# A change to a kernel

A Trainium2 kernel in Tile. Each change is traced through the code before it is run; then its result is given, and at the end why.

## The inputs

From the reference program:

~~~python
kernel_name = 'mk_gps_d1_gnn_r8_a1f707'
~~~

The reference program's inputs, by name, type and shape:

~~~text
x: float32 [1250, 512]
src: int32 [40000]
dst: int32 [40000]
edge_attr_20: float32 [40000, 20]
edge_attr_3: float32 [40000, 3]
edge_weight: float32 [40000]
L0_gnn_W_in2f_s: float32 [128, 128]
L0_gnn_W_in2f_v: float32 [128, 128]
L0_gnn_Wf1: float32 [20, 128]
L0_gnn_bf1: float32 [128]
L0_gnn_Wf2: float32 [128, 768]
L0_gnn_bf2: float32 [768]
L0_gnn_W1_s: float32 [256, 128]
L0_gnn_W1_v: float32 [256, 128]
L0_gnn_W2_s: float32 [128, 128]
L0_gnn_W2_v: float32 [128, 128]
L0_mix_Wq: float32 [512, 512]
L0_mix_bq: float32 [512]
L0_mix_Wk: float32 [512, 512]
L0_mix_bk: float32 [512]
L0_mix_Wv: float32 [512, 512]
L0_mix_bv: float32 [512]
L0_mix_Wo: float32 [512, 512]
L0_mix_bo: float32 [512]
L0_mix_gamma: float32 [512]
L0_mix_beta: float32 [512]
L0_ffn_router_w: float32 [8, 512]
L0_ffn_w_gate: float32 [8, 512, 1024]
L0_ffn_w_up: float32 [8, 512, 1024]
L0_ffn_w_down: float32 [8, 1024, 512]
~~~

## The kernel

This version passes the check below. Parts that the changes do not touch are left out, as marked.

~~~python
import math
from contextlib import ExitStack
import concourse.bass as bass
import concourse.tile as tile
from concourse import mybir
from concourse.masks import make_identity
from concourse.ap import dram_disjoint_views
from concourse._compat import with_exitstack
F32 = mybir.dt.float32
F32R = mybir.dt.float32r
BF16 = mybir.dt.bfloat16
F16 = mybir.dt.float16
I32 = mybir.dt.int32
AF = mybir.ActivationFunctionType
OP = mybir.AluOpType
AX = mybir.AxisListType
PSUM = bass.MemoryType.PSUM
DRAM = bass.MemoryType.DRAM
P = 128
N = 1250
D = 512
C = 128
E = 40000
NT = (N + P - 1) // P
NCH = (E + P - 1) // P
GC = 4
GL = 8
LE = GL * P
# ... lines 29 to 33 left out
RS = 39 * P
MW = 8 * 128 + 16
RBF = 20
NH = 8
NE = 8
# ... lines 39 to 41 left out
NS = NE * SB
LN_EPS = 1e-5
# ... lines 44 to 48 left out
def rows(t):
    return min(P, N - t * P)
@with_exitstack
def gps_layer(ctx: ExitStack, tc: tile.TileContext, a, out):
    nc = tc.nc
    V, S, T, G = nc.vector, nc.scalar, nc.tensor, nc.gpsimd
    consts = ctx.enter_context(tc.tile_pool(name="consts", bufs=1))
    dram = ctx.enter_context(tc.tile_pool(name="dram", bufs=1, space=DRAM))
    def row_bcast(pool, name, width):
        t = pool.tile([P, width], F32, name=name + "_b")
        nc.sync.dma_start(t, bass.AP(tensor=a[name].tensor, offset=a[name].offset,
                                     ap=[[0, P], [1, width]]))
        return t
    x = consts.tile([P, NT, D], F32, name="x")
    S.preload_act_table_set("natural_log_exp_and_others")
    ident = consts.tile([P, P], F32, name="ident")
    make_identity(nc, ident)
    jp = consts.tile([P, P], I32, name="jp")
    G.iota(jp, pattern=[[1, P]], base=0, channel_multiplier=-1)
    lower = consts.tile([P, P], F32, name="lower")
    V.tensor_scalar(lower, jp, 0.0, None, op0=OP.is_lt)
    trash_i = consts.tile([P, 1], I32, name="trash_i")
    G.iota(trash_i, pattern=[[0, 1]], base=N, channel_multiplier=1)
    trash = consts.tile([P, 1], F32, name="trash")
    V.tensor_copy(trash, trash_i)
    place = consts.tile([P, 1], F32, name="place")
    V.tensor_scalar(place, trash, -float(N), None, op0=OP.add)
# ... lines 76 to 78 left out
    V.tensor_scalar(trash1, trash, 1.0, None, op0=OP.add)
    num_i = consts.tile([P, P], I32, name="num_i")
    G.iota(num_i, pattern=[[1, P]], base=0, channel_multiplier=0)
    num = consts.tile([P, P], F32, name="num")
    V.tensor_copy(num, num_i)
    before = consts.tile([P, P], BF16, name="before")
    V.tensor_scalar(before, jp, 0.0, None, op0=OP.is_gt)
    ones_b = consts.tile([P, P], BF16, name="ones_b")
    V.memset(ones_b, 1.0)
    first_i = consts.tile([P, NE], I32, name="first_i")
    G.iota(first_i, pattern=[[SB * P, NE]], base=0, channel_multiplier=0)
    first_slot = consts.tile([P, NE], F32, name="first_slot")
    V.tensor_copy(first_slot, first_i)
    e_i = consts.tile([P, NE], I32, name="e_i")
    G.iota(e_i, pattern=[[-1, NE]], base=NE, channel_multiplier=0)
    e_rank = consts.tile([P, NE], F32, name="e_rank")
    V.tensor_copy(e_rank, e_i)
    zd = dram.tile([N, D], F32, name="zd")
    table = dram.tile([N, D], F32, name="table")
    tab3 = dram.tile([3, N, D], BF16, name="tab3")
    sums = dram.tile([RS, MW], F32, name="sums")
# ... lines 100 to 103 left out
    to_d = dram.tile([P, NCH], F16, name="to_d")
    yb_d = dram.tile([9, NCH * P], BF16, name="yb_d")
    def rsqrt(pool, r, v, width, n=P):
        y = pool.tile([P, width], F32, name="rs_y")
        S.activation(y[:n], v, AF.Ln)
        S.activation(y[:n], y[:n], AF.Exp, scale=-0.5)
        h = pool.tile([P, width], F32, name="rs_h")
        V.tensor_mul(h[:n], y[:n], y[:n])
        V.tensor_mul(h[:n], h[:n], v)
        V.tensor_scalar(h[:n], h[:n], -0.5, 1.5, op0=OP.mult, op1=OP.add)
        V.tensor_mul(r, y[:n], h[:n])
    def norm_stats(pool, src):
        mv = pool.tile([P, NT, 2], F32, name="mv")
        V.memset(mv, 1.0)
        for t in range(NT):
            n = rows(t)
            st = pool.tile([P, 6], F32, name="bnst", bufs=3)
            V.bn_stats(st[:n], src[:n, t, :])
            V.bn_aggr(mv[:n, t, :], st[:n])
        ve = pool.tile([P, NT], F32, name="ve")
        V.tensor_scalar(ve, mv[:, :, 1], LN_EPS, None, op0=OP.add)
        r = pool.tile([P, NT], F32, name="rstd")
        rsqrt(pool, r, ve, NT)
        return mv, r
    def normed(dst, src, mv, r, t):
        n = rows(t)
        V.tensor_scalar(dst, src, mv[:n, t, 0:1], r[:n, t:t + 1],
                        op0=OP.subtract, op1=OP.mult)
    def softplus_shifted(pool, dst, src, n, w, bias=None, scale=1.0):
        b = 0.0 if bias is None else bias
        u = pool.tile([P, w], F32, name="sp_u")
        S.activation(u[:, :n], src, AF.Abs, bias=b, scale=scale)
        S.activation(u[:, :n], u[:, :n], AF.Exp, scale=-1.0)
        S.activation(u[:, :n], u[:, :n], AF.Ln, bias=one, scale=1.0)
        r = pool.tile([P, w], F32, name="sp_r")
        if bias is None:
            V.tensor_scalar(r[:, :n], src, scale, 0.0, op0=OP.mult, op1=OP.max)
        else:
            V.tensor_scalar(r[:, :n], src, bias, 0.0, op0=OP.add, op1=OP.max)
        return lambda: V.scalar_tensor_tensor(dst, u[:, :n], -LOG2, r[:, :n],
                                              op0=OP.add, op1=OP.add)
    ep = ExitStack()
    epool = ep.enter_context(tc.tile_pool(name="epool", bufs=1))
    ry0 = epool.tile([P, NCH], F32, name="ry0")
    yc = epool.tile([P, NCH, 3], F32, name="yc")
    to_f = epool.tile([P, NCH], F32, name="to_f")
    row_i = epool.tile([P, NCH], I32, name="row_i")
# ... lines 151 to 214 stand in the diff
            k = 0
            for l, r_ in PASSES:
# ... lines 217 to 401 stand in the diff
            near = pt_.tile([P, NCH], F32, name="near")
            V.tensor_scalar(near, cnt[:, :, 0], 2.0, None, op0=OP.is_equal)
            V.tensor_mul(two, two, near)
            V.tensor_add(near, cnt[:, :, 2], cnt[:, :, 3])
            V.scalar_tensor_tensor(near, near, 0.5, two, op0=OP.is_gt, op1=OP.mult)
            V.tensor_sub(two, two, near)
            many = pt_.tile([P, NCH], BF16, name="many")
            V.scalar_tensor_tensor(many, cnt[:, :, 0], 2.5, near, op0=OP.is_gt, op1=OP.add)
            pm = ps1.tile([P, NCH], F32, name="ps")
            T.matmul(pm, before, many, start=True, stop=True)
            pt = ps1.tile([P, NCH], F32, name="ps")
            T.matmul(pt, ones_b, many, start=True, stop=True)
            run = [pt_.tile([P, NCH], F32, name=f"run{k}") for k in range(2)]
            V.tensor_copy(run[0], pt)
            k, d = 0, 1
            while d < NCH:
                V.tensor_copy(run[1 - k][:, :d], run[k][:, :d])
                V.tensor_add(run[1 - k][:, d:], run[k][:, d:], run[k][:, :NCH - d])
                k, d = 1 - k, 2 * d
            slot = pt_.tile([P, NCH], F32, name="slot")
            V.tensor_sub(slot, run[k], pt)
            V.tensor_add(slot, slot, pm)
            mx = pt_.tile([P, 1], F32, name="mx")
            V.tensor_scalar(mx, run[k][:, NCH - 1:], OV + 0.5, None, op0=OP.is_gt)
            bsum = pt_.tile([P, 1], F32, name="bsum")
            V.tensor_add(bsum, bad[:, 0:1], bad[:, 1:2])
            V.tensor_add(bsum, bsum, mx)
            bb = pt_.tile([P, 1], BF16, name="bb")
            V.tensor_copy(bb, bsum)
            pb = ps1.tile([P, 1], F32, name="ps")
            T.matmul(pb, ones_b, bb, start=True, stop=True)
            V.tensor_copy(bad_i, pb[0:1, :])
            own = pt_.tile([P, NCH], F32, name="own")
            own_i = pt_.tile([P, 2, NCH], I32, name="own_i")
            nc.sync.dma_start(own_i, bass.AP(tensor=a["base"].tensor, offset=a["base"].offset,
                                             ap=[[0, P], [1, 2 * NCH]]))
            base = pt_.tile([P, 2, NCH], F32, name="base")
            V.tensor_copy(base, own_i)
            V.tensor_add(own, to_f, base[:, 0])
            V.tensor_mul(two, two, base[:, 1])
            V.tensor_add(own, own, two)
            fits, spare = two, near
            V.tensor_scalar(fits, slot, OV - 0.5, None, op0=OP.is_lt)
            V.tensor_scalar(spare, base[:, 0], trash, None, op0=OP.add)
            V.scalar_tensor_tensor(slot, slot, float(RO), spare, op0=OP.add, op1=OP.subtract)
            V.tensor_mul(slot, slot, fits)
            V.tensor_add(slot, slot, spare)
# ... lines 449 to 562 stand in the diff
        p2w = p2x.enter_context(tc.tile_pool(name="p2w", bufs=2))
        w1r = p2.tile([96, C], F32, name="w1r")
        V.memset(w1r, 0.0)
        for o in (0, 32, 64):
            nc.sync.dma_start(w1r[o:o + RBF, :], a["Wf1"])
            if o != 32:
                nc.sync.dma_start(w1r[o + RBF:o + RBF + 1, :], a["bf1"])
        w1s = p2.tile([96, C], F32R, name="w1s")
        V.tensor_copy(w1s, w1r)
        V.tensor_sub(w1s[64:96], w1r[64:96], w1s[64:96].bitcast(F32))
        stack = []
        for k in range(3):
            st = p2.tile([96, LE], F32R, name=f"st{k}")
            V.memset(st.bitcast(F32), 1.0)
            stack.append(st)
        w2r = p2.tile([P, 4 * C], F32, name="w2r")
# ... lines 579 to 591 left out
        wn_i = p2.tile([P, 1], I32, name="wn_i")
# ... lines 593 to 602 left out
        def load_group(g):
            lo = g * LE
            w = min(LE, NCH * P - lo)
            st = stack[g % 3]
            for o, d in ((0, f_hi), (32, f_lo), (64, f_hi)):
                nc.sync.dma_start(st[o:o + RBF, :w].bitcast(F32), d[:, lo:lo + w])
            rb = p2w.tile([W3, LE], BF16, name="rb", bufs=3)
            nc.sync.dma_start(rb[:, :w], bass.AP(tensor=rel_d.tensor, offset=rel_d.offset + lo,
                                                 ap=[[0, W3], [1, w]]))
            yr = p2w.tile([9, LE], BF16, name="yr", bufs=3)
            nc.sync.dma_start(yr[:, :w], yb_d[:, lo:lo + w])
            j = nc.values_load(jb_i[0:1, g:g + 1], engines=[mybir.EngineType.SP],
                               min_val=0, max_val=N - WN,
                               skip_runtime_bounds_check_because="it is clamped to that above")
            t3 = p2w.tile([W3, D], BF16, name="t3", bufs=3)
            tv = p2w.tile([W3, C], F32, name="tv", bufs=3)
            for k in range(3):
                nc.sync.dma_start(t3[k * WN:(k + 1) * WN, :], tab3[k, bass.ds(j, WN), :])
                nc.sync.dma_start(tv[k * WN:(k + 1) * WN, :],
                                  table[bass.ds(j, WN), (k + 1) * C:(k + 2) * C])
            groups[g] = (st, rb, yr, t3, tv)
        def hots_start(g):
            _, rb, _, _, _ = groups[g]
# ... lines 626 to 641 left out
        def hots_b(hg):
# ... lines 643 to 645 left out
            V.tensor_mul(hb[:, o:o + w], ha[:, o:o + w], pyb.pop(hg)[:W3, :w])
        def hidden_units(hg):
            st, o = groups[hg // 2][0], (hg % 2) * GC * P
            w = half_w(hg)
            ph = ps2.tile([P, GC * P], F32, name="ph", bufs=1)
            T.matmul(ph[:, :w], w1s, st[:, o:o + w], start=True, stop=True)
            u = p2w.tile([P, GC * P], F32, name="u")
            S.activation(u[:, :w], ph[:, :w], AF.Abs)
            yield
            h = p2w.tile([P, GC * P], F32, name="h")
            V.tensor_scalar(h[:, :w], ph[:, :w], 0.0, None, op0=OP.max)
            S.activation(u[:, :w], u[:, :w], AF.Exp, scale=-1.0)
            yield
            S.activation(u[:, :w], u[:, :w], AF.Ln, bias=half, scale=0.5)
            yield
            G.tensor_add(h[:, :w], h[:, :w], u[:, :w])
            yield
            yield
            hs = p2w.tile([P, 2, GC * P], F32R, name="hs", bufs=4)
            S.copy(hs[:, 0, :w], h[:, :w])
            yield
            V.tensor_sub(hs[:, 1, :w], h[:, :w], hs[:, 0, :w].bitcast(F32))
            hidden[hg] = hs
        def products(c):
            hg, k = divmod(c, GC)
            g = hg // 2
            cols = slice(k * P, (k + 1) * P)
            eo = slice((c % GL) * P, (c % GL + 1) * P)
# ... lines 674 to 676 left out
            T.matmul(pwf, ones_r[0:64], b2s, start=True, stop=False)
            for x_, y_ in ((1, 0), (0, 1), (0, 0)):
                T.matmul(pwf, hs[:, x_, cols], w2s[:, y_], start=False, stop=(x_ + y_ == 0))
            filt[c] = pw
            pg = ps2.tile([P, 4, C], F32, name="pg")
            _, _, _, t3, tv = groups[g]
# ... lines 683 to 690 left out
                dotp[hg] = ps2.tile([P, GC, C], F32, name="pd")
# ... lines 692 to 695 left out
        def scale(c):
# ... lines 697 to 699 left out
        def messages(c):
            w, pg, pd = scaled.pop(c), took.pop(c), dotp[c // GC]
# ... lines 702 to 758 left out
        pl = p2x.enter_context(tc.tile_pool(name="pl", bufs=2))
        def add_first(o, idc, k, dst):
            px = ps2.tile([P, P], F32, name="ph", bufs=1)
# ... lines 762 to 794 left out
        with tc.If(bad_v > 0):
# ... lines 796 to 799 left out
            fr = pl.tile([RBF + 1, P], F32, name="fr_s")
# ... lines 801 to 844 left out
    with tc.tile_pool(name="p3", bufs=1) as p3, \
            tc.tile_pool(name="p3w", bufs=2) as p3w, \
            tc.tile_pool(name="ps3", bufs=8, space=PSUM) as ps3:
# ... lines 848 to 854 left out
        for t in range(NT):
# ... lines 856 to 864 left out
            for hf in range(2):
                pt = ps3.tile([P, 4, P], F32, name="ps")
# ... lines 867 to 869 left out
            p1t = ps3.tile([P, 4, P], F32, name="ps")
# ... lines 871 to 878 left out
            po = ps3.tile([P, 4, C], F32, name="ps")
# ... lines 880 to 885 left out
    with tc.tile_pool(name="p4", bufs=1) as p4, \
            tc.tile_pool(name="p4w", bufs=2) as p4w, \
            tc.tile_pool(name="ps4", bufs=8, space=PSUM) as ps4:
# ... lines 889 to 895 left out
        mv, r = norm_stats(p4w, x)
        for t in range(NT):
# ... lines 898 to 902 left out
            pt = ps4.tile([P, 4, P], F32, name="ps")
            for j in range(4):
                T.transpose(pt[:, j, :n], z[:n, j * P:(j + 1) * P], ident[:n, :n])
            zT = p4w.tile([P, 4, P], F32, name="zT")
            S.copy(zT[:, :, :n], pt[:, :, :n])
            pl = ps4.tile([P, NE], F32, name="ps")
# ... lines 909 to 915 left out
        G.iota(dmy_i, pattern=[[P, NT]], base=1, channel_multiplier=1)
# ... lines 917 to 919 left out
        V.tensor_scalar(valid, tok, float(N), None, op0=OP.is_le)
        oh = p4.tile([P, 2, NT, NE], F32, name="oh")
        def best(l, k):
            top = p4.tile([P, NT], F32, name=f"top{k}")
            V.tensor_reduce(top, l, AX.X, OP.max)
            eq = p4.tile(shape, F32, name=f"eq{k}")
# ... lines 926 to 946 left out
        pos = ps4.tile([P, NT + 1, NE], F32, name="ps")
        T.matmul(pos, before, mb, start=True, stop=False)
# ... lines 949 to 954 left out
        cnt = p4.tile([1, NE], F32, name="cnt")
# ... lines 956 to 963 left out
        V.tensor_scalar(si, si, 7, None, op0=OP.arith_shift_right)
# ... lines 965 to 970 left out
        with tc.tile_pool(name="p4t", bufs=1) as p4t:
# ... lines 972 to 986 left out
            pid = ps4.tile([P, NS], F32, name="ps")
            for i in range(2 * NT):
                T.matmul(pid, at_row[:, i, :], id_blk[:, i, :], start=(i == 0), stop=(i == 2 * NT - 1))
            pwt = ps4.tile([P, NS], F32, name="ps")
# ... lines 991 to 995 left out
        ids = p4.tile([P, NS], F32, name="ids")
# ... lines 997 to 1000 left out
        V.tensor_scalar(off, ids, 0.0, trash1, op0=OP.is_equal, op1=OP.mult)
# ... lines 1002 to 1009 left out
        with tc.tile_pool(name="p5w", bufs=10) as p5w, \
                tc.tile_pool(name="p5r", bufs=3) as p5r, \
                tc.tile_pool(name="p5", bufs=1) as p5, \
                tc.tile_pool(name="p5x", bufs=2) as p5x:
            def piece(src):
                raw = p5r.tile([P, src.shape[1] * src.shape[2]], F32, name="raw")
# ... lines 1016 to 1020 left out
            PASSES = ((1, 0), (0, 1), (0, 0))
            CAP = NB * P
            for e in range(NE):
                xT = p5x.tile([P, 2, 4, CAP], F32R, name="xT")
                for b in range(NB):
# ... lines 1026 to 1028 left out
                    pt = ps4.tile([P, 4, P], F32, name="ps")
                    for j in range(4):
                        T.transpose(pt[:, j, :], xg[:, j * P:(j + 1) * P], ident)
                    cols = slice(b * P, (b + 1) * P)
# ... lines 1033 to 1035 left out
                for c in range(4):
                    fs = slice(c * 256, (c + 1) * 256)
# ... lines 1038 to 1042 left out
                        pg, pu = (ps4.tile([P, 512], F32, name="ps") for _ in range(2))
# ... lines 1044 to 1057 left out
                for b in range(NB):
                    s = e * SB + b
                    cols = slice(b * P, (b + 1) * P)
                    py = ps4.tile([P, D], F32, name="ps")
# ... lines 1062 to 1080 left out
        with tc.If(most > NB), tc.tile_pool(name="p6", bufs=1) as p6:
            for e in range(NE):
                nb = nc.values_load(nbi[0:1, e:e + 1], min_val=0, max_val=SB)
                with tc.For_i(NB, nb, 1) as b:
# ... lines 1085 to 1094 left out
                    pt = ps4.tile([P, 4, P], F32, name="ps")
# ... lines 1096 to 1102 left out
                        pg, pu = (ps4.tile([P, P], F32, name="ps") for _ in range(2))
# ... lines 1104 to 1108 left out
                    py = ps4.tile([P, D], F32, name="ps")
# ... lines 1110 to 1114 left out
def kernel(**inputs):
# ... lines 1116 to 1130 left out
    src, dst = i["src"], i["dst"]
    to = np.concatenate([src, np.arange(N + P - (NCH * P - E), N + P, dtype=src.dtype)])
# ... lines 1133 to 1168 left out
~~~

## The check

Each version is built for the chip and then run in the instruction-level simulator with its race detector on. The run must end, and the outputs must be finite and agree with the reference within bounds. A version can fail by a data race, a semaphore race, a deadlock, NaN or inf, wrong values, a read of memory that it has not written, or a refusal by the build. The simulator fills memory that was never written with NaN and refuses most reads of bytes that still belong to an earlier tile. Tile gives a tile its slot at its first write; tiles of one tag take their slots in the order in which the code first writes them, while other ready work may be reordered; a deadlock over slots is found when the kernel is built. The race detector takes semaphore waits and drains, with what follows from them, as order. Queue order serves between TensorE's matmuls and transposes, except in the row-tile case below; on another engine it does not order a compute instruction's write after an earlier compute instruction's read, whatever the distance. It also counts as data races, when nothing orders them, two engines on one PSUM bank and 32-partition quadrant, reads included; two matmuls from different row tiles of one tiling mode into one bank and quadrant; and two Pool instructions in which different Q7 cores both read or both write the same 16 partitions, the cores being counted from each operand's start partition. A wait on an engine's compute instruction covers its earlier compute instructions. Most reads of SBUF or PSUM bytes last written under another tensor's name are refused, padding included.

## Change 1, to the kernel above

~~~diff
--- before.py
+++ after.py
@@ -151,64 +151,51 @@
     jb_i = epool.tile([1, NG], I32, name="jb_i")
     bad_i = epool.tile([1, 1], I32, name="bad_i")
     ones_r = epool.tile([P, P], F32R, name="ones_r")
-    def elu1(pool, dst, ps, n):
-        e = pool.tile([P, D], F32, name="elu_e")
-        S.activation(e[:n], ps[:n], AF.Exp)
-        G.tensor_scalar(e[:n], e[:n], 1.0, None, op0=OP.min)
-        V.scalar_tensor_tensor(dst, ps[:n], 0.0, e[:n], op0=OP.max, op1=OP.add)
+    PASSES = ((1, 0), (0, 1), (0, 0))
     with tc.tile_pool(name="p1", bufs=1) as p1, \
             tc.tile_pool(name="p1w", bufs=2) as p1w, \
             tc.tile_pool(name="ptw", bufs=2) as ptw, \
-            tc.tile_pool(name="ps1", bufs=4, space=PSUM) as ps1, \
-            tc.tile_pool(name="ps1c", bufs=2, space=PSUM) as ps1c, \
-            tc.tile_pool(name="ps1kv", bufs=1, space=PSUM) as ps1kv:
-        to_i = p1.tile([P, 2, NCH], I32, name="to_i")
-        nc.sync.dma_start(to_i[:, 1], a["to_n"])
-        nc.sync.dma_start(to_i[:, 0], a["to_pc"])
-        to_h = p1.tile([P, NCH], F16, name="to_h")
-        V.tensor_copy(to_h, to_i[:, 1])
-        nc.sync.dma_start(to_d, to_h)
-        V.tensor_copy(to_f, to_i[:, 0])
-        xins = {}
-        def load_x(t):
-            xin = p1w.tile([P, D], F32, name="xin", bufs=3)
-            nc.sync.dma_start(xin[:rows(t)], a["x"][t * P:t * P + rows(t), :])
-            xins[t] = xin
-        load_x(0)
-        load_x(1)
-        def split_w(dst, src):
-            for j, rows_of in enumerate(src):
-                raw = p1w.tile([P, D], F32, name="w_raw")
-                nc.scalar.dma_start(raw, rows_of)
-                S.copy(dst[:, 0, j, :], raw)
-                G.tensor_sub(dst[:, 1, j, :], raw, dst[:, 0, j, :].bitcast(F32))
-        def by_feature(k):
-            v = a[k][C:D, :].rearrange("(c i) f -> i c f", i=3)
-            return [a[k][0:C, :]] + [v[i] for i in range(3)]
-        w_raw = p1w.tile([P, 2, C], F32, name="w_in_raw", bufs=1)
-        nc.scalar.dma_start(w_raw[:, 0, :], a["W_in2f_s"])
-        nc.scalar.dma_start(w_raw[:, 1, :], a["W_in2f_v"])
-        w_in = p1.tile([P, 2, 2, C], F32R, name="w_in")
-        S.copy(w_in[:, 0], w_raw)
-        G.tensor_sub(w_in[:, 1], w_raw, w_in[:, 0].bitcast(F32))
-        wk, wv = (p1.tile([P, 2, 4, D], F32R, name=k) for k in ("wk", "wv"))
-        split_w(wk, by_feature("Wk"))
-        split_w(wv, by_feature("Wv"))
+            tc.tile_pool(name="ps1", bufs=3, space=PSUM) as ps1, \
+            tc.tile_pool(name="ps1k", bufs=2, space=PSUM) as ps1k, \
+            tc.tile_pool(name="ps1c", bufs=1, space=PSUM) as ps1c, \
+            ExitStack() as top, ExitStack() as kvx, \
+            tc.manual_schedule():
+        tc.keep_in_program_order(S.preload_act_table_set("natural_log_exp_and_others"))
+        ps1kv = kvx.enter_context(tc.tile_pool(name="ps1kv", bufs=1, space=PSUM))
         gamma_b, beta_b = (p1.tile([P, D], F32, name=k + "_b") for k in ("gamma", "beta"))
-        for w, k in ((gamma_b, "gamma"), (beta_b, "beta")):
-            nc.scalar.dma_start(w, bass.AP(tensor=a[k].tensor, offset=a[k].offset,
-                                           ap=[[0, P], [1, D]]))
         kvo = p1.tile([P, 2, 4, D], F32R, name="kvo")
         ksum = p1.tile([P, 4, 2], F32, name="ksum")
         bias_r = p1.tile([P, 2, D], F32R, name="bias_r")
+        w_in = p1.tile([P, 2, 2, C], F32R, name="w_in")
+        wk, wv = (p1.tile([P, 2, 4, D], F32R, name=k) for k in ("wk", "wv"))
+        kv = p1.tile([P, 4, P], F32, name="kv")
+        nil = p1.tile([1, 2 * (P + 2)], F32R, name="nil")
+        vts = [p1.tile([P, 4, P + 2], F32, name=f"vt{k}") for k in range(2)]
+        pkv = [ps1kv.tile([P, 2, P + 2], F32, name=f"pkv{k}") for k in range(2)]
+        bad = p1.tile([P, 2], F32, name="bad")
         ZW = MW // 8
         zero = p1.tile([P, ZW], F32, name="zero")
-        G.memset(zero, 0.0)
         def zero_sums(k):
             nc.sync.dma_start(
                 sums[k * P:(k + 1) * P, :].rearrange("p (j c) -> p j c", j=8),
                 zero[:, None, :].to_broadcast([P, 8, ZW]))
-        PASSES = ((1, 0), (0, 1), (0, 0))
+        def start():
+            to_i = p1.tile([P, 2, NCH], I32, name="to_i")
+            nc.sync.dma_start(to_i[:, 1], a["to_n"])
+            nc.sync.dma_start(to_i[:, 0], a["to_pc"])
+            to_h = p1.tile([P, NCH], F16, name="to_h")
+            V.tensor_copy(to_h, to_i[:, 1])
+            nc.sync.dma_start(to_d, to_h)
+            V.tensor_copy(to_f, to_i[:, 0])
+            G.memset(zero, 0.0)
+            G.memset(kv, 0.0)
+            G.memset(ksum, 0.0)
+            V.memset(nil.bitcast(F32), 0.0)
+            for vt in vts:
+                V.memset(vt[:, :, P:], 1.0)
+            for k in range(2):
+                T.matmul(pkv[k].rearrange("p j c -> p (j c)"), nil[:, :P], nil,
+                         start=True, stop=False)
         def product(ps, n, lhs, rhs, b):
             h = slice(64 * (b // 2), 64 * (b // 2) + 64)
             T.matmul(ps[:n], ones_r[h, :n], bias_r[h, b % 2, :], start=True, stop=False)
@@ -217,185 +204,289 @@
                 for j in range(4):
                     k += 1
                     T.matmul(ps[:n], lhs[:, l, j, :n], rhs[:, r_, j, :], start=False, stop=(k == 12))
-        def two_parts(dst, ps, n):
-            S.copy(dst[:, 0, :, :n], ps[:, :, :n])
-            V.tensor_sub(dst[:, 1, :, :n], ps[:, :, :n], dst[:, 0, :, :n].bitcast(F32))
-        def features_first(t):
+        def blocks(k):
+            if k == "Wo":
+                return [a[k][j * P:(j + 1) * P, :] for j in range(4)]
+            v = a[k][C:D, :].rearrange("(c i) f -> i c f", i=3)
+            return [a[k][0:C, :]] + [v[i] for i in range(3)]
+        def split_weights(parts):
+            raws = {}
+            todo = [(dst, j, src) for dst, k in parts for j, src in enumerate(blocks(k))]
+            for i in range(0, len(todo) + 2, 2):
+                for k in (i, i + 1):
+                    if k < len(todo):
+                        raws[k] = p1w.tile([P, D], F32, name="w_raw", bufs=4)
+                        nc.sync.dma_start(raws[k], todo[k][2])
+                yield
+                for k in (i - 2, i - 1):
+                    if 0 <= k < len(todo):
+                        dst, j, _ = todo[k]
+                        raw = raws.pop(k)
+                        S.copy(dst[:, 0, j, :], raw)
+                        G.tensor_sub(dst[:, 1, j, :], raw, dst[:, 0, j, :].bitcast(F32))
+        def by_two(steps):
+            for _ in steps:
+                next(steps, None)
+                yield
+        def small_weights():
+            w_raw = p1w.tile([P, 2, C], F32, name="w_in_raw", bufs=1)
+            nc.sync.dma_start(w_raw[:, 0, :], a["W_in2f_s"])
+            nc.sync.dma_start(w_raw[:, 1, :], a["W_in2f_v"])
+            pb = top.enter_context(tc.tile_pool(name="pb", bufs=1))
+            b_raw = pb.tile([P, 2, D], F32, name="b_raw")
+            G.memset(b_raw, 0.0)
+            for b, k in enumerate(("bk", "bv", "bq", "bo")):
+                for o in (0, 32):
+                    o += 64 * (b // 2)
+                    nc.sync.dma_start(b_raw[o:o + 1, b % 2, :],
+                                      a[k].rearrange("(o d) -> o d", o=1))
+            ones = pb.tile([P, P], F32, name="ones")
+            V.memset(ones, 1.0)
+            V.tensor_copy(ones_r, ones)
+            yield
+            yield
+            S.copy(w_in[:, 0], w_raw)
+            G.tensor_sub(w_in[:, 1], w_raw, w_in[:, 0].bitcast(F32))
+            G.tensor_copy(bias_r, b_raw)
+            for o in (32, 96):
+                G.tensor_sub(bias_r[o:o + 32], b_raw[o:o + 32], bias_r[o:o + 32].bitcast(F32))
+            top.close()
+            yield
+            for w, k in ((gamma_b, "gamma"), (beta_b, "beta")):
+                nc.sync.dma_start(w, bass.AP(tensor=a[k].tensor, offset=a[k].offset,
+                                             ap=[[0, P], [1, D]]))
+            yield
+            yield from by_two(directions())
+            yield from features()
+        def norm_steps(src, dst, n, k):
+            bn = p1w.tile([P, 6], F32, name=k + "bn")
+            mv1 = p1w.tile([P, 2], F32, name=k + "mv")
+            V.bn_stats(bn[:n], src)
+            V.bn_aggr(mv1[:n], bn[:n])
+            ve, r1, y, h = (p1w.tile([P, 1], F32, name=k + v) for v in ("ve", "r1", "y", "h"))
+            V.tensor_scalar(ve[:n], mv1[:n, 1:2], LN_EPS, None, op0=OP.add)
+            S.activation(y[:n], ve[:n], AF.Ln)
+            S.activation(y[:n], y[:n], AF.Exp, scale=-0.5)
+            yield
+            V.tensor_mul(h[:n], y[:n], y[:n])
+            V.tensor_mul(h[:n], h[:n], ve[:n])
+            V.tensor_scalar(h[:n], h[:n], -0.5, 1.5, op0=OP.mult, op1=OP.add)
+            V.tensor_mul(r1[:n], y[:n], h[:n])
+            V.tensor_scalar(dst, src, mv1[:n, 0:1], r1[:n], op0=OP.subtract, op1=OP.mult)
+            yield
+        def load_x(t):
+            xin = p1w.tile([P, D], F32, name="xin", bufs=3)
+            nc.sync.dma_start(xin[:rows(t)], a["x"][t * P:t * P + rows(t), :])
+            return xin
+        def by_feature(t, got):
             n = rows(t)
-            zT = p1w.tile([P, 2, 4, P], F32R, name="zT", bufs=3)
+            zT = p1w.tile([P, 2, 4, P], F32R, name="zT", bufs=4)
             ps = ps1.tile([P, 4, P], F32, name="ps")
             T.transpose(ps[:, 0, :n], x[:n, t, 0:C], ident[:n, :n])
             vec = x[:n, t, C:D].rearrange("p (c i) -> p i c", i=3)
             for i in range(3):
                 T.transpose(ps[:, 1 + i, :n], vec[:, i, :], ident[:n, :n])
-            two_parts(zT, ps, n)
-            return zT
-        zTs = {}
-        def rstd(st, src, n):
-            bn = p1w.tile([P, 6], F32, name=st + "bn")
-            mv1 = p1w.tile([P, 2], F32, name=st + "mv")
-            V.bn_stats(bn[:n], src)
-            V.bn_aggr(mv1[:n], bn[:n])
-            ve = p1w.tile([P, 1], F32, name=st + "ve")
-            V.tensor_scalar(ve[:n], mv1[:n, 1:2], LN_EPS, None, op0=OP.add)
-            r1 = p1w.tile([P, 1], F32, name=st + "r")
-            rsqrt(p1w, r1[:n], ve[:n], 1, n)
-            return mv1[:n, 0:1], r1[:n]
+            yield
+            S.copy(zT[:, 0, :, :n], ps[:, :, :n])
+            yield
+            V.tensor_sub(zT[:, 1, :, :n], ps[:, :, :n], zT[:, 0, :, :n].bitcast(F32))
+            yield
+            got.append(zT)
+        def elu1(dst, ps, n):
+            e = p1w.tile([P, D], F32, name="elu_e")
+            S.activation(e[:n], ps[:n], AF.Exp)
+            yield
+            V.tensor_scalar(e[:n], e[:n], 1.0, None, op0=OP.min)
+            V.scalar_tensor_tensor(dst, ps[:n], 0.0, e[:n], op0=OP.max, op1=OP.add)
+            yield
         def node(t):
             n = rows(t)
-            if t + 2 < NT:
-                load_x(t + 2)
-            xin = xins.pop(t)
-            m, r = rstd("x", xin[:n], n)
-            V.tensor_scalar(x[:n, t, :], xin[:n], m, r, op0=OP.subtract, op1=OP.mult)
-            zT = zTs[t] = features_first(t)
+            xin = load_x(t)
+            yield
+            yield
+            yield from norm_steps(xin[:n], x[:n, t, :], n, "x")
+            got = []
+            yield from by_feature(t, got)
+            zT, = got
+            pk = ps1k.tile([P, D], F32, name="pk")
+            product(pk, n, zT, wk, 0)
+            yield
+            pv = ps1k.tile([P, D], F32, name="pk")
+            product(pv, n, zT, wv, 1)
+            kb = p1w.tile([P, D], F32, name="kb", bufs=4)
+            yield from elu1(kb[:n], pk, n)
+            vt = vts[t % 2]
+            S.copy(vt[:n, :, :P], pv[:n].rearrange("p (j c) -> p j c", j=4))
             pt = ps1.tile([P, 4, C], F32, name="ps")
             for j in range(4):
                 for k, (l, r_) in enumerate(PASSES):
                     T.matmul(pt[:n, j, :], zT[:, l, j, :n], w_in[:, r_, min(j, 1), :],
                              start=(k == 0), stop=(k == 2))
+            yield
+            for j in range(4):
+                T.matmul(pkv[j // 2][:, j % 2, :], kb[:n, j * P:(j + 1) * P], vt[:n, j, :],
+                         start=False, stop=(t == NT - 1 and j % 2 == 1))
             tb = p1w.tile([P, D], F32, name="tb")
             S.activation(tb[:n], pt[:n].rearrange("p j c -> p (j c)"), AF.Copy,
                          scale=1.0 / math.sqrt(C))
+            yield
             nc.sync.dma_start(table[t * P:t * P + n, :], tb[:n])
             for l in range(3):
                 t3 = p1w.tile([P, D], BF16, name="t3", bufs=3)
                 S.copy(t3[:n], tb[:n])
+                yield
                 nc.sync.dma_start(tab3[l, t * P:t * P + n, :], t3[:n])
                 if l < 2:
                     G.tensor_sub(tb[:n], tb[:n], t3[:n])
-        vts = [p1.tile([P, 4, P + 2], F32, name=f"vt{k}") for k in range(2)]
-        for vt in vts:
-            V.memset(vt[:, :, P:], 1.0)
-        pkv = [ps1kv.tile([P, 2, P + 2], F32, name=f"pkv{k}") for k in range(2)]
-        nil = p1.tile([1, 2 * (P + 2)], F32R, name="nil")
-        V.memset(nil.bitcast(F32), 0.0)
-        for k in range(2):
-            T.matmul(pkv[k].rearrange("p j c -> p (j c)"), nil[:, :P], nil, start=True, stop=False)
-        def keys_values(t):
-            n = rows(t)
-            pk = ps1.tile([P, D], F32, name="ps")
-            product(pk, n, zTs[t], wk, 0)
-            kb = p1w.tile([P, D], F32, name="kb")
-            elu1(p1w, kb[:n], pk, n)
-            pv = ps1.tile([P, D], F32, name="ps")
-            product(pv, n, zTs.pop(t), wv, 1)
-            vt = vts[t % 2]
-            S.copy(vt[:n, :, :P], pv[:n].rearrange("p (j c) -> p j c", j=4))
-            kvs[t] = kb, vt
-        kvs = {}
-        def sum_values(t):
-            n = rows(t)
-            kb, vt = kvs.pop(t)
-            for j in range(4):
-                T.matmul(pkv[j // 2][:, j % 2, :], kb[:n, j * P:(j + 1) * P], vt[:n, j, :],
-                         start=False, stop=(t == NT - 1 and j % 2 == 1))
-        kv = p1.tile([P, 4, P], F32, name="kv")
-        G.memset(kv, 0.0)
-        G.memset(ksum, 0.0)
+                    yield
         def values_out():
             for j in range(4):
                 for h in range(2):
                     b = slice(64 * h, 64 * h + 64)
-                    V.tensor_copy(kv[b, j, b], pkv[j // 2][b, j % 2, b])
-                    V.tensor_copy(ksum[b, j, h:h + 1], pkv[j // 2][b, j % 2, P:P + 1])
+                    (V.tensor_copy, S.copy)[h](kv[b, j, b], pkv[j // 2][b, j % 2, b])
+                    (V.tensor_copy, S.copy)[h](ksum[b, j, h:h + 1], pkv[j // 2][b, j % 2, P:P + 1])
+            kvx.close()
+            ws = []
+            for j in range(2):
+                ws.append(p1w.tile([P, D], F32, name="w_raw", bufs=4))
+                nc.sync.dma_start(ws[j], blocks("Wo")[j])
+            yield
             pkt = ps1.tile([P, 4, P], F32, name="ps")
             for j in range(4):
                 T.transpose(pkt[:, j, :], kv[:, j, :], ident)
+            yield
             kvt = p1.tile([P, 4, P], F32, name="kvt")
             S.copy(kvt, pkt)
+            yield
             for j in range(4):
-                w = p1w.tile([P, D], F32, name="w_raw")
-                nc.scalar.dma_start(w, a["Wo"][j * P:(j + 1) * P, :])
                 po = ps1.tile([P, D], F32, name="ps")
-                T.matmul(po, kvt[:, j, :], w, start=True, stop=True)
+                T.matmul(po, kvt[:, j, :], ws[j], start=True, stop=True)
+                yield
                 S.copy(kvo[:, 0, j, :], po)
+                if j < 2:
+                    ws.append(p1w.tile([P, D], F32, name="w_raw", bufs=4))
+                    nc.sync.dma_start(ws[j + 2], blocks("Wo")[j + 2])
+                yield
                 V.tensor_sub(kvo[:, 1, j, :], po, kvo[:, 0, j, :].bitcast(F32))
-        qs = {}
-        def query_weights():
-            wq = p1.tile([P, 2, 4, D], F32R, name="wk")
-            split_w(wq, by_feature("Wq"))
-            qs["w"] = wq
+            yield
         def queries(t):
             n = rows(t)
-            zT = features_first(t)
-            pq = ps1.tile([P, D], F32, name="ps")
-            product(pq, n, zT, qs["w"], 2)
-            q = p1w.tile([P, NH, 64], F32, name="q", bufs=3)
-            elu1(p1w, q[:n].rearrange("p h d -> p (h d)"), pq, n)
-            qs[t] = q
-        def transposed(t):
-            n = rows(t)
-            qf = qs[t].rearrange("p h d -> p (h d)")
-            pt = ps1.tile([P, 4, P], F32, name="ps")
-            for j in range(4):
-                T.transpose(pt[:, j, :n], qf[:n, j * P:(j + 1) * P], ident[:n, :n])
-            return pt
-        def divided(t):
-            n = rows(t)
-            q = qs[t]
+            got = []
+            yield from by_feature(t, got)
+            zT, = got
+            pq = ps1k.tile([P, D], F32, name="pk")
+            product(pq, n, zT, wq, 2)
+            yield
+            qf = p1w.tile([P, D], F32, name="kb", bufs=4)
+            q = qf.rearrange("p (h d) -> p h d", h=NH)
+            yield from elu1(qf[:n], pq, n)
+            while t > 0 and not attending:
+                yield
+            def transposed():
+                pt = psq.tile([P, 4, P], F32, name="pt")
+                for j in range(4):
+                    T.transpose(pt[:, j, :n], qf[:n, j * P:(j + 1) * P], ident[:n, :n])
+                return pt
+            pt = transposed()
+            yield
             qT = p1w.tile([P, 4, P], F32, name="qT")
-            S.copy(qT[:, :, :n], transposed(t)[:, :, :n])
+            S.copy(qT[:, :, :n], pt[:, :, :n])
+            yield
             pden = ps1.tile([P, NH], F32, name="ps")
             for j in range(4):
                 T.matmul(pden[:n, 2 * j:2 * j + 2], qT[:, j, :n], ksum[:, j, :],
                          start=True, stop=True)
+            yield
             den = p1w.tile([P, NH], F32, name="den")
             V.tensor_scalar(den[:n], pden[:n], 1e-6, None, op0=OP.max)
             V.reciprocal(den[:n], den[:n])
             V.tensor_mul(q[:n], q[:n], den[:n, :, None].to_broadcast([n, NH, 64]))
-        def attended(t):
-            n = rows(t)
-            load_x(t)
-            xin = xins.pop(t)
+            yield
+            xin = load_x(t)
+            pt = transposed()
+            yield
+            qT = p1w.tile([P, 2, 4, P], F32R, name="zT", bufs=4)
+            S.copy(qT[:, 0, :, :n], pt[:, :, :n])
+            yield
+            V.tensor_sub(qT[:, 1, :, :n], pt[:, :, :n], qT[:, 0, :, :n].bitcast(F32))
             G.tensor_add(xin[:n], xin[:n], beta_b[:n])
-            qT = p1w.tile([P, 2, 4, P], F32R, name="qTs")
-            two_parts(qT, transposed(t), n)
-            po = ps1.tile([P, D], F32, name="ps")
+            yield
+            po = ps1k.tile([P, D], F32, name="pk")
             product(po, n, qT, kvo, 3)
-            y = p1w.tile([P, D], F32, name="y")
+            yield
+            y = p1w.tile([P, D], F32, name="tb")
             S.copy(y[:n], po[:n])
+            yield
             G.tensor_add(y[:n], y[:n], x[:n, t, :])
-            m, r = rstd("y", y[:n], n)
-            V.tensor_scalar(y[:n], y[:n], m, r, op0=OP.subtract, op1=OP.mult)
+            yield
+            yield from norm_steps(y[:n], y[:n], n, "y")
             G.tensor_mul(y[:n], y[:n], gamma_b[:n])
+            yield
             G.tensor_add(x[:n, t, :], xin[:n], y[:n])
         pos = p1.tile([P, 2], F16, name="pos")
-        V.memset(pos, 1.0)
-        V.tensor_copy(pos[:, 1:2], place)
         cnt = p1.tile([P, NCH, 4], F32, name="cnt")
-        V.memset(cnt[:, :, 2:4], 0.0)
-        pcs, ids_of = {}, {}
+        CB = P // 2
+        pcs = ps1c.tile([P, 2, CB, 4], F32, name="pcs")
         QC = 10
+        ids_of, eqs = {}, {}
         def counted(k):
             for j0, j1, lo, hi in ((0, 2, 0, NCH), (2, 3, 0, NCH - 1), (3, 4, 2, NCH)):
-                u0, u1 = max(lo, k * P), min(hi, (k + 1) * P)
-                S.copy(cnt[:, u0:u1, j0:j1], pcs[k][:, u0 - k * P:u1 - k * P, j0:j1])
-        def same_targets(d):
+                u0, u1 = max(lo, k * CB), min(hi, (k + 1) * CB)
+                S.copy(cnt[:, u0:u1, j0:j1], pcs[:, k % 2, u0 - k * CB:u1 - k * CB, j0:j1])
+        def load_ids(q):
+            lo, hi = max(q - 1, 0), min(q + QC + 2, NCH)
+            ids = ptw.tile([P, (QC + 3) * P], F16, name="ids")
+            nc.sync.dma_start(ids[:, :(hi - lo) * P],
+                              bass.AP(tensor=to_d.tensor, offset=to_d.offset + lo * P,
+                                      ap=[[0, P], [1, (hi - lo) * P]]))
+            ids_of[q] = ids
+        def compare(d):
             q = d // QC * QC
-            lo, hi = max(q - 1, 0), min(q + QC + 2, NCH)
-            if d == q:
-                ids = ptw.tile([P, (QC + 3) * P], F16, name="ids")
-                nc.sync.dma_start(ids[:, :(hi - lo) * P],
-                                  bass.AP(tensor=to_d.tensor, offset=to_d.offset + lo * P,
-                                          ap=[[0, P], [1, (hi - lo) * P]]))
-                ids_of[q] = ids
+            lo = max(q - 1, 0)
             a0, a1 = max(d - 1, 0), min(d + 3, NCH)
-            eq = ptw.tile([P, 4, P], F16, name="eq", bufs=8)
+            eq = ptw.tile([P, 4, P], F16, name="eq", bufs=2 * EQ)
             V.tensor_scalar(eq[:, :a1 - a0, :].rearrange("p c e -> p (c e)"),
                             ids_of[q][:, (a0 - lo) * P:(a1 - lo) * P],
                             to_f[:, d:d + 1], None, op0=OP.is_equal)
+            eqs[d] = eq
+            if d % QC == QC - 1 and d + 1 + QC < NCH:
+                load_ids(d + 1 + QC)
+        def count(d):
+            eq, a0 = eqs.pop(d), max(d - 1, 0)
             for c, k in ((d, 0), (d - 1, 2), (d + 2, 3)):
                 if 0 <= c < NCH:
                     w = 2 if k == 0 else 1
-                    if c // P not in pcs:
-                        pcs[c // P] = ps1c.tile([P, P, 4], F32, name="pc")
-                    T.matmul(pcs[c // P][:, c % P, k:k + w], eq[:, c - a0, :], pos[:, :w],
+                    T.matmul(pcs[:, c // CB % 2, c % CB, k:k + w], eq[:, c - a0, :], pos[:, :w],
                              start=True, stop=True)
-            if d % P == 1 and d > P:
-                counted(d // P - 1)
+            if d % CB == 1 and d > CB:
+                counted(d // CB - 1)
+        def same_targets():
+            V.memset(pos, 1.0)
+            V.tensor_copy(pos[:, 1:2], place)
+            V.memset(cnt[:, :, 2:4], 0.0)
+            load_ids(0)
+            load_ids(QC)
+            yield
+            yield
+            done = 0
+            for d in range(0, NCH, EQ):
+                for k in range(d, min(d + EQ, NCH)):
+                    compare(k)
+                for k in range(done, d):
+                    count(k)
+                done = d
+                yield
+            for k in range(done, NCH):
+                count(k)
+            if (NCH - 1) % CB < 1:
+                counted(NCH // CB - 1)
+            counted(NCH // CB)
+            yield
+            while not ready:
+                yield
+            yield from targets()
         def targets():
-            pt_ = px.enter_context(tc.tile_pool(name="pt", bufs=1))
+            pt_ = top.enter_context(tc.tile_pool(name="pt", bufs=1))
             two = pt_.tile([P, NCH], F32, name="two")
             V.tensor_scalar(two, cnt[:, :, 1], -0.5, place, op0=OP.mult, op1=OP.add)
             V.tensor_scalar(two, two, 0.0, None, op0=OP.is_gt)
@@ -449,114 +540,153 @@
             V.tensor_sub(slot, slot, own)
             V.tensor_mul(slot, slot, many)
             V.tensor_add(row_i, own, slot)
-        px = ExitStack()
-        node(0)
-        node(1)
-        bad = p1.tile([P, 2], F32, name="bad")
-        with tc.tile_pool(name="pd", bufs=1) as pd:
-            b_raw = pd.tile([P, 2, D], F32, name="b_raw")
-            G.memset(b_raw, 0.0)
-            for b, k in enumerate(("bk", "bv", "bq", "bo")):
-                for o in (0, 32):
-                    o += 64 * (b // 2)
-                    nc.scalar.dma_start(b_raw[o:o + 1, b % 2, :],
-                                        a[k].rearrange("(o d) -> o d", o=1))
-            G.tensor_copy(bias_r, b_raw)
-            for o in (32, 96):
-                G.tensor_sub(bias_r[o:o + 32], b_raw[o:o + 32], bias_r[o:o + 32].bitcast(F32))
-            ones = pd.tile([P, P], F32, name="ones")
-            V.memset(ones, 1.0)
-            V.tensor_copy(ones_r, ones)
+            yield
+            top.close()
+        def directions():
+            pd = top.enter_context(tc.tile_pool(name="pd", bufs=1))
             wt = pd.tile([P, NCH], F32, name="wt")
             nc.sync.dma_start(wt, a["w_pc"])
+            yield
+            yield
+            yield
             V.tensor_scalar(ry0, wt, Y0, None, op0=OP.mult)
+            yield
             for k in ("r_pc", "r_n"):
                 r3 = pd.tile([P, NCH, 3], F32, name="r3")
                 yb = pd.tile([P, 3, NCH], F32, name="yb")
                 nc.sync.dma_start(r3, a[k].rearrange("p (c i) -> p c i", i=3))
+                yield
+                yield
+                yield
                 sq = yb.rearrange("p i c -> p c i")
                 V.tensor_mul(sq, r3, r3)
+                yield
                 ss = pd.tile([P, NCH], F32, name="ss")
                 V.tensor_reduce(ss, sq, AX.X, OP.add)
+                yield
                 ir = pd.tile([P, NCH], F32, name="ir")
                 rsqrt(pd, ir, ss, NCH)
+                yield
                 irb = ir[:, :, None].to_broadcast([P, NCH, 3])
                 if k == "r_pc":
                     V.scalar_tensor_tensor(yc, r3, Y1 / Y0, irb, op0=OP.mult, op1=OP.mult)
+                    yield
+                    yield
                     continue
                 V.scalar_tensor_tensor(yb.rearrange("p i c -> p c i"), r3,
                                        Y1 / Y0 / math.sqrt(3.0), irb, op0=OP.mult, op1=OP.mult)
+                yield
                 for l in range(3):
                     y3 = pd.tile([P, 3, NCH], BF16, name="y3", bufs=2)
                     V.tensor_copy(y3, yb)
+                    yield
                     if l < 2:
                         V.tensor_sub(yb, yb, y3)
+                        yield
                     nc.sync.dma_start(yb_d[3 * l:3 * l + 3, :].rearrange("k (p c) -> p k c", p=P), y3)
-        with tc.tile_pool(name="pd", bufs=1) as pd:
+                    yield
+            top.close()
+            pd = top.enter_context(tc.tile_pool(name="pd", bufs=1))
             fg_i = pd.tile([NG, LE], I32, name="fg_i")
             nc.sync.dma_start(fg_i, a["from_g"])
+            yield
+            yield
+            yield
             fg = pd.tile([NG, LE], F32, name="fg")
             V.tensor_copy(fg, fg_i)
+            yield
             jb = pd.tile([NG, 1], F32, name="jb")
             V.tensor_scalar(jb, fg[:, 0:1], float(N - WN), None, op0=OP.min)
+            yield
             V.tensor_scalar(fg, fg, jb, None, op0=OP.subtract)
+            yield
             rel = pd.tile([NG, LE], BF16, name="rel")
             V.tensor_copy(rel, fg)
+            yield
             nc.sync.dma_start(rel_d, rel)
+            yield
             V.memset(bad, 0.0)
+            yield
             V.tensor_reduce(bad[:NG, 0:1], fg, AX.X, OP.max)
+            yield
             V.tensor_reduce(bad[:NG, 1:2], fg, AX.X, OP.min)
+            yield
             V.tensor_scalar(bad[:, 0:1], bad[:, 0:1], WN - 0.5, None, op0=OP.is_gt)
+            yield
             V.tensor_scalar(bad[:, 1:2], bad[:, 1:2], 0.0, None, op0=OP.is_lt)
+            yield
             jb_r = p1.tile([1, NG], I32, name="jb_r")
             nc.sync.dma_start(jb_r, a["from_g"][:, 0:1].rearrange("g o -> o g"))
+            yield
             jb_f = p1.tile([1, NG], F32, name="jb_f")
             V.tensor_copy(jb_f, jb_r)
+            yield
             V.tensor_scalar(jb_f, jb_f, float(N - WN), None, op0=OP.min)
+            yield
             V.tensor_copy(jb_i, jb_f)
-        pf = ExitStack()
-        pfp = pf.enter_context(tc.tile_pool(name="pf", bufs=2))
+            yield
+            top.close()
         FP = 10
         FW = RBF * NCH // FP
         flat = [d.rearrange("k e -> (k e)").rearrange("(p w) -> p w", p=P)
                 for d in (a["fT"], f_hi[:, :], f_lo[:, :])]
-        def features(q):
-            cols = slice(q * FW, (q + 1) * FW)
-            fr = pfp.tile([P, FW], F32, name="fr")
-            nc.sync.dma_start(fr, flat[0][:, cols])
-            fh = pfp.tile([P, FW], F32R, name="fh")
-            fl = pfp.tile([P, FW], F32R, name="fl")
-            S.copy(fh, fr)
-            G.tensor_sub(fl, fr, fh.bitcast(F32))
-            nc.sync.dma_start(flat[1][:, cols], fh.bitcast(F32))
-            nc.sync.dma_start(flat[2][:, cols], fl.bitcast(F32))
-        EQ = 18
-        ZN = RS // P
-        for i in range(2 * NT + 3):
-            if i + 2 < NT:
-                node(i + 2)
-            if i == NT:
-                query_weights()
-            for f, o in ((keys_values, 0), (sum_values, 1), (queries, NT), (values_out, NT + 1),
-                         (divided, NT + 1), (attended, NT + 2)):
-                if f is values_out:
-                    if i == o:
-                        f()
-                elif 0 <= i - o < NT:
-                    f(i - o)
-            for d in range(i * EQ, min((i + 1) * EQ, NCH)):
-                same_targets(d)
-            if i < FP:
-                features(i)
-            for k in range(ZN * i // (2 * NT), min(ZN, ZN * (i + 1) // (2 * NT))):
-                zero_sums(k)
-            if i == FP:
-                pf.close()
-            if (i + 1) * EQ >= NCH > i * EQ:
-                counted(NCH // P - 1)
-                counted(NCH // P)
-                targets()
-        px.close()
+        def features():
+            pfp = top.enter_context(tc.tile_pool(name="pf", bufs=3))
+            fs = {}
+            for q in range(FP + 2):
+                if q < FP:
+                    fs[q] = [pfp.tile([P, FW], F32 if k == "fr" else F32R, name=k)
+                             for k in ("fr", "fh", "fl")]
+                    nc.sync.dma_start(fs[q][0], flat[0][:, q * FW:(q + 1) * FW])
+                if 1 <= q <= FP:
+                    fr, fh, fl = fs[q - 1]
+                    S.copy(fh, fr)
+                    G.tensor_sub(fl, fr, fh.bitcast(F32))
+                if q >= 2:
+                    cols = slice((q - 2) * FW, (q - 1) * FW)
+                    nc.sync.dma_start(flat[1][:, cols], fs[q - 2][1].bitcast(F32))
+                    nc.sync.dma_start(flat[2][:, cols], fs[q - 2][2].bitcast(F32))
+                yield
+            top.close()
+            ready.append(True)
+        EQ = 7
+        R0 = 1
+        jobs = []
+        start()
+        attending, ready = [], []
+        def advance():
+            done = [j for j in jobs if next(j, j) is j]
+            for j in done:
+                jobs.remove(j)
+        zeros = iter(range(RS // P))
+        def rounds(k):
+            for _ in range(k):
+                advance()
+                z = next(zeros, None)
+                if z is not None:
+                    zero_sums(z)
+        jobs += [node(0), small_weights(), split_weights([(wk, "Wk"), (wv, "Wv")])]
+        rounds(3)
+        jobs += [node(1)]
+        rounds(3)
+        jobs.append(same_targets())
+        for t in range(2, NT):
+            jobs.insert(t, node(t))
+            rounds(3)
+        rounds(6)
+        wq = p1.tile([P, 2, 4, D], F32R, name="wk")
+        jobs.append(split_weights([(wq, "Wq")]))
+        rounds(6)
+        jobs.append(values_out())
+        rounds(2)
+        with tc.tile_pool(name="psq", bufs=2, space=PSUM) as psq:
+            for t in range(NT):
+                jobs.append(queries(t))
+                rounds(3)
+                if t == 2:
+                    attending.append(True)
+            while jobs:
+                rounds(1)
     with tc.tile_pool(name="p2", bufs=1) as p2, \
             tc.tile_pool(name="ps2", bufs=2, space=PSUM) as ps2:
         p2x = ExitStack()
~~~

### Trace

1. The diff, hunk by hunk.
- Hunk 1: PSUM pools become `ps1` (3), `ps1k` (2), `ps1c` (1), with `ps1kv` on the stack `kvx`. `tc.manual_schedule()` is added. Set-up moves into `start()`.
- Hunk 2: `node`, `values_out`, `queries` and `same_targets` become generators. New tags are `pk`, `kb` (4), `zT` (4), `w_raw` (4), `eq` (14), a two-half `pcs`, and `pt` in pool `psq`. `values_out` alternates `V.tensor_copy` and `S.copy`.
- Hunk 3: `directions` and `features` become generators with pools on `top`. A round-robin driver `rounds` replaces the loop.

2. PSUM banks. `ps1` 3, `ps1k` 2, `pcs` 2·64·4·4 = 2048 bytes = 1, `pkv0` and `pkv1` at 1040 bytes each = 2. The total is 8. `psq` needs 2 and opens after `rounds(2)`; `kvx.close()` runs in the first step of `values_out`, so the total is 8 again.

3. Round numbers. `node(0)` and `node(1)` start at rounds 1 and 4, `node(t)` at 3t+1 for t≥2, `same_targets` at 7. `node(9)` starts at 28. Rounds 31-36 idle on, the `Wq` split starts at 37, `values_out` at 43, `queries(t)` at 45+3t. `attending` is set after round 53.

4. Steps of `node`: s1 load, s3-s4 norm, s5 transposes, s6 `S.copy(zT)`, s7 `V.tensor_sub`, s8 `product(pk, ...)`, s9 `product(pv, ...)` and Exp, s10 end of `elu1`, s11 `vt` copy and `pt` matmuls, s12 `pkv` matmuls and `tb`, s13-s18 the `t3` chain. `node(9)` sums into `pkv` at round 39, before `values_out` reads at 43. It reads `wk` at 35, before `wq` takes the tag at round 38. Both orders hold.

5. Are weights written before first use? `split_weights` with 8 blocks loads at rounds 1-4 and splits pair (i-2, i-1) after the yield. `wk` blocks 0,1 are split at round 3 (i=2 resumes there), 2,3 at round 4, `wv` at 5 and 6; `node(0)` reads them at 8 and 9. The `w_raw` loads of blocks 4,5 come at round 3 after raws 0,1 are consumed in that step, so 4 slots suffice. `bias_r` and `w_in` are written at round 3. `wq` is complete by round 40, first read at 48. `kvo`: `kvt` at 45, block j takes rounds 46+2j to 48+2j, the last `V.tensor_sub` at 54. `queries(0)` reaches `product(po, ...)` at its step 15 or later, round 59. Closed.

6. Do the `pk` slots suffice? Per node, `pk` is written at s8 and last read at s10; `pv` is written at s9 and read at s11. With node t starting at round 1: `pk` 8-10, `pv` 9-11; the next node's `pk` is written at 11, `pv` at 12. At 11 only `pv` is live. The order within a round does not matter for that count. In `queries`, `pq` lives s4-s6. `po` is written at s15 and read at s16. `queries(0)` starts at 45, `po` 59-60; `queries(1)` finishes `elu1` at 53 and goes on at 54 with `attending` set, so nothing is delayed. `pq` of t lives 48+3t to 50+3t, `po` 59+3t to 60+3t. At round 60: older jobs first, so `po(0)` is read, and `pq(4)` is written. At 62: `po(1)` is written while `pq(4)` is still to be read, two live. Two slots hold.

7. Tag `ps` (3 slots). In `node`, `ps` lives s5-s7 and `pt` s11-s12. Offsets of 3 give at most `ps(t+2)` and `pt(t)` together, plus the last reads of neighbours already issued. In rounds 45-54: `by_feature` one, `po` of `values_out` up to two in turn, `pden` at round 54-55. At round 48: `values_out` finishes `po(0)` and writes `po(1)`, and `queries(1)` writes `ps`; two live. `targets` adds `pm`, `pt`, `pb`, all read within a single step. `same_targets` takes 45 trips from round 9, so `targets` runs at about round 55; `pm`, `pt` and at most one older tile (`pden(0)`, read later in round 55, or `ps(3)`). This needs a count, in step 8.

8. Exact round of `targets`. Rounds 7 and 8 are the two yields. d = 0, 7, …, 308 is 45 trips, rounds 9-53. Round 54 runs the tail counts and yields. Round 55 runs `targets`, provided `ready` is set: `directions` has about 60 steps, by two from round 5, ending near 35; `features` takes 12 more, so `ready` is set near 48. `same_targets` stands before every `queries` job in `jobs`.
Steps of `queries(0)`: s1 45 transposes, s2 46, s3 47, s4 48 product, s5 49 Exp, s6 50, s7 51 `transposed`, s8 52 `qT`, s9 53 `pden`, s10 54 `den`. So `pden(0)` lives 53-54, correcting step 7, and `po(0)` comes at s14, round 58, still after 54; this corrects step 6 to `po` 58+3t to 59+3t against `pq` 48+3t to 50+3t, at most two live. `queries(1)` has `pden` at 56-57. `queries(3)` writes `ps` at 54 and reads it at 55 and 56. At round 55 `ps(3)`, `pm`, `pt` are live: three. `pb` is written after `V.tensor_add(slot, slot, pm)` and `V.tensor_sub(slot, run[k], pt)`, so a freed slot exists unless slots rotate strictly, and allocation from a free pool fits.

9. Other SBUF tags. `zT` (4): `zT` lives s2-s4, `qT` s12-s14; few are live. `kb`: `qf` lives s6-s11, three at most. `xin` (3): loaded at s11, last read at s20 (s15 copy, s16 add, s17-s18 norm, s19 mul, s20 add). `xin(t+3)` is loaded at s11+9 = s20 of t, and the older job runs first in that round. It fits exactly. `tb` (2): `node` holds it s12-s17, six rounds, two live; `y` lives s15-s20, likewise two. `t3` (3): written s13, s15, s17, each read within a round. `psq`: s7-s8 and s11-s13, two at most. `eq`: 7 compared, then the previous 7 counted, 14 slots. `ids` (2): `load_ids(20)` follows `compare(9)`, the last reader of `ids_of[0]`.

10. `pcs` halves. `counted(k)` fires at d = 64(k+1)+1; column c=64k+63 gets slot 2 at d=c+1, already issued. Half k%2 is rewritten from d = 64(k+2)-2, later. Tail: 312 % 64 = 56, chunk 3 was counted at d=257, `counted(4)` covers 256-312. Both halves share one bank, within one tensor, where Tile serializes two engines.

11. `values_out`: VectorE reads partitions 0-63 and ScalarE 64-127 of `pkv`, different quadrants, which the Trainium skill's page PSUM — Partial Sum Buffer allows. In `elu1` the VectorE read of `pk` follows the Exp through `e`. `G.` operands are all SBUF.

12. Pool order. `ps1kv` closes before `psq` opens. The `top` pools open and close one after another in SBUF. The SBUF total cannot be formed; `qTs` and `q` are gone and `zT`, `w_raw`, `eq`, `pf` grow, with `pt` open beside the full `p1w`.

13. Weighing. No certain fault was found. The risks are slot assignment at round 55 under `manual_schedule`, SBUF space, and the tight `xin` count. The riskiest new access is ScalarE beside VectorE on `pkv`, closed by `b = slice(64 * h, 64 * h + 64)`. The forecast is a pass.

Verdict before the run: it passes the check (chance of passing: 62 in 100).

### Result

The version passed the check.

## Why change 1 passed

A near version read memory that it had not written, or went out of bounds:

~~~text
RuntimeError: Attempt to read data for sbuf tensor wv_147 (id: 37) accessed memory that's uninitialized
~~~

From that version to this one:

~~~diff
--- before.py
+++ after.py
@@ -213,14 +213,16 @@
             raws = {}
             todo = [(dst, j, src) for dst, k in parts for j, src in enumerate(blocks(k))]
-            for i in range(len(todo) + 2):
-                if i < len(todo):
-                    raws[i] = p1w.tile([P, D], F32, name="w_raw", bufs=3)
-                    nc.sync.dma_start(raws[i], todo[i][2])
-                if i >= 2:
-                    dst, j, _ = todo[i - 2]
-                    raw = raws.pop(i - 2)
-                    S.copy(dst[:, 0, j, :], raw)
-                    G.tensor_sub(dst[:, 1, j, :], raw, dst[:, 0, j, :].bitcast(F32))
-                yield
+            for i in range(0, len(todo) + 2, 2):
+                for k in (i, i + 1):
+                    if k < len(todo):
+                        raws[k] = p1w.tile([P, D], F32, name="w_raw", bufs=4)
+                        nc.sync.dma_start(raws[k], todo[k][2])
+                yield
+                for k in (i - 2, i - 1):
+                    if 0 <= k < len(todo):
+                        dst, j, _ = todo[k]
+                        raw = raws.pop(k)
+                        S.copy(dst[:, 0, j, :], raw)
+                        G.tensor_sub(dst[:, 1, j, :], raw, dst[:, 0, j, :].bitcast(F32))
         def by_two(steps):
             for _ in steps:
@@ -347,5 +349,5 @@
             ws = []
             for j in range(2):
-                ws.append(p1w.tile([P, D], F32, name="w_raw", bufs=3))
+                ws.append(p1w.tile([P, D], F32, name="w_raw", bufs=4))
                 nc.sync.dma_start(ws[j], blocks("Wo")[j])
             yield
@@ -363,5 +365,5 @@
                 S.copy(kvo[:, 0, j, :], po)
                 if j < 2:
-                    ws.append(p1w.tile([P, D], F32, name="w_raw", bufs=3))
+                    ws.append(p1w.tile([P, D], F32, name="w_raw", bufs=4))
                     nc.sync.dma_start(ws[j + 2], blocks("Wo")[j + 2])
                 yield
~~~

The tightest place is the race in issue order between `split_weights([(wk, "Wk"), (wv, "Wv")])` and `node(0)`. Tile derives its dependencies from the traced access history, so a read traced before its writer does not wait for that writer; the rule that decides the case is the order in which the generators emit code. `node(0)` stands first in `jobs` and runs `product(pk, n, zT, wk, 0)` in round 8 and `product(pv, n, zT, wv, 1)` in round 9.

The near version had `for i in range(len(todo) + 2):`, one block a round, splitting `todo[i - 2]` in round i+1. The `wk` blocks were written in rounds 3 to 6, in time. The `wv` blocks were written in rounds 7 to 10, and `node(0)` runs before the splitter in round 9, so blocks 2 and 3 of `wv` were unwritten at the read. That fits the message, which names "sbuf tensor wv_147" as uninitialized; it names no instruction, but the other reads of `wv`, the splitter's own and those of `node(1)` from round 12 on, follow their writes.

This version has `for i in range(0, len(todo) + 2, 2):`, two blocks a round: `wk` is split in rounds 3 and 4, `wv` in rounds 5 and 6. With loads placed before the `yield` and splits after it, four `w_raw` tiles are live at once, which `bufs=4` matches.

On a chip. No chip run of this version is shown, and a pass in the simulator leaves that open.

The trace in hindsight. The forecast was right, and step 5 decided it: `wv` is split in rounds 5 and 6 and read in round 9.

Step 5's rounds for the loads and splits hold, and `wq` is complete by round 40 as it says. Step 4's "takes the tag at round 38" is false: blocks 0,1 of `wq` are split in round 39, which is its first write. Steps 5 and 6 put the `po` product at step 15 of `queries`, and step 7 put `pden` at rounds 54-55; step 8 itself corrects these to step 14 and to rounds 53-54. Step 8's "about 60 steps" is false: `directions` has 44 yields, so by two it takes rounds 5 to 26, `features` takes rounds 27 to 38, and `ready` is set in round 39, not near 48; `targets` still runs in round 55. Step 1 calls `kb`, `zT`, `w_raw` and `eq` new tags, but the kernel before the change already had them. Step 4's "s13-s18" holds. Step 8's `pb` slot and step 12's SBUF total were unproved; the pass settles both for the build and simulator.

To carry over. When a kernel is rewritten as generators advanced in turn, count for each shared tile the round of its last write and of its first read, including the order of jobs within a round. A read traced before its writer gets no wait.
